# A change to a kernel

A Trainium2 kernel in raw Bass. Each change is traced through the code before it is run; then its result is given, and at the end why.

## The inputs

From the reference program:

~~~python
kernel_name = 'mk_xattn_ffn_d2_seqx_r4_9eacf6'
~~~

The reference program's inputs, by name, type and shape:

~~~text
x: float32 [8, 100, 256]
ctx_768: float32 [8, 361, 192]
mask_BxS2_bf1: bool [8, 361]
L0_xattn_Wq: float32 [256, 256]
L0_xattn_bq: float32 [256]
L0_xattn_Wk: float32 [192, 256]
L0_xattn_bk: float32 [256]
L0_xattn_Wv: float32 [192, 256]
L0_xattn_bv: float32 [256]
L0_xattn_Wo: float32 [256, 256]
L0_xattn_bo: float32 [256]
L0_ffn_Wg: float32 [256, 8]
L0_ffn_bg: float32 [8]
L0_ffn_W1: float32 [8, 256, 1024]
L0_ffn_b1: float32 [8, 1024]
L0_ffn_W2: float32 [8, 1024, 256]
L0_ffn_b2: float32 [8, 256]
L1_xattn_g_norm: float32 [256]
L1_xattn_Wq: float32 [256, 512]
L1_xattn_Wkv: float32 [192, 1024]
L1_xattn_null_kv: float32 [2, 64]
L1_xattn_q_scale: float32 [64]
L1_xattn_k_scale: float32 [64]
L1_xattn_Wo: float32 [512, 256]
L1_xattn_g_out: float32 [256]
L1_ffn_router_w: float32 [64, 256]
L1_ffn_e_bias: float32 [64]
L1_ffn_Wg: float32 [64, 256, 128]
L1_ffn_Wu: float32 [64, 256, 128]
L1_ffn_Wd: float32 [64, 128, 256]
L1_ffn_SWg: float32 [256, 256]
L1_ffn_SWu: float32 [256, 256]
L1_ffn_SWd: float32 [256, 256]
~~~

## The kernel

This version passes the check below. Parts that the changes do not touch are left out, as marked.

~~~python
import numpy as np
import concourse.bass as bass
from concourse import mybir
F32 = mybir.dt.float32
F32R = mybir.dt.float32r
I32 = mybir.dt.int32
U32 = mybir.dt.uint32
U8 = mybir.dt.uint8
ACT = mybir.ActivationFunctionType
ALU = mybir.AluOpType
AX = mybir.AxisListType
P = 128
# ... lines 13 to 18 stand in the diff
SCALE0 = 16 ** -0.5
LOOK = 3
AHEAD = 2
NPB = 4
SLOT_V = 3 * 512
def build(nc, a):
    sb = nc.alloc_sbuf_tensor
    sem = nc.alloc_semaphore
    psum = nc.alloc_psum_tensor("psum", [P, 8, 512], F32)
    x = sb("x", [NQ, B + 1, D], F32)
    ident = sb("ident", [P, P], F32)
# ... lines 30 to 36 left out
    kT_all = sb("kT_all", [P, 4 * (B + 1) * (NKV + 1)], F32)
# ... lines 38 to 41 left out
    qm_at = nc.sbuf_base
# ... lines 43 to 45 left out
    probs = sb("probs", [NQ, NPB, 2, NKV + 1], F32)
    negmax = sb("negmax", [NQ, NPB, 2], F32)
    sums = sb("sums", [NQ, 2, 16], F32)
    inv_sums = sb("inv_sums", [NQ, 16], F32)
    probsT = [sb("probsT0", [P, 3, 2 * NQ], F32)]
    probsT1_at = nc.sbuf_base
    probsT.append(sb("probsT1", [P, 3, 2 * NQ], F32))
# ... lines 53 to 59 stand in the diff
        "q (c n) -> q c n", c=2)]
    CTX0 = B + 1
    xn = sb("xn", [NQ, D], F32)
    xnT = sb("xnT", [P, 2, NQ], F32)
# ... lines 64 to 70 left out
    wk0 = wk0[0:DCC]
    wv0 = wv0[0:DCC + 1]
# ... lines 73 to 81 left out
    vals_arena = v_all[:, :, :, :].rearrange("p b t n -> p (b t n)")
    def carve(arena, at, shape):
        n = int(np.prod(shape))
        view = arena[:, at[0]:at[0] + n]
        at[0] += n
        names = " ".join("abc"[:len(shape)])
        return view.rearrange(f"p ({names}) -> p {names}", **{k: v for k, v in zip("abc", shape)})
    def carve_r(name, base, at, shape):
        n = int(np.prod(shape))
        view = nc.alloc_sbuf_tensor_at(name, [P, n], F32R, offset=base + 4 * at[0])[:, :]
        at[0] += n
# ... lines 93 to 95 left out
    w1_e = [carve(vals_arena, at_v, (2, H0)) for _ in range(2)]
    w2_e = [carve(vals_arena, at_v, (HC, D)) for _ in range(2)]
# ... lines 98 to 109 left out
    earlier = sb("earlier", [NQ, NQ], F32)
# ... lines 111 to 126 left out
    xs_dram = nc.dram_tensor("xs_dram", [(NBLK + 2) * P, D], F32, kind="Internal").ap()
    ys_dram = nc.dram_tensor("ys_dram", [NBLK * P, D], F32, kind="Internal").ap()
    HD1, SCALE1 = 64, 8.0
# ... lines 130 to 147 stand in the diff
    mask_bias = [flat(ctx_nat[p])[0:NQ, 0:NKV + 1] for p in range(2)]
    wo1 = sb("wo1", [P, 4, D], F32)
    g_norm = sb("g_norm", [NQ, D], F32)
# ... lines 151 to 154 left out
    mask_u8 = sb("mask_u8", [NQ, B + 1, NKV], U8)
# ... lines 156 to 185 left out
    stage_arena = nc.alloc_sbuf_tensor_at("stage_arena", [P, 3136], F32, offset=qm_at)[:, :]
# ... lines 187 to 193 left out
    we = [carve(vals_arena, at_v, (WALL,)) for _ in range(2)]
    we_high = [carve_r(f"we_high{p}", vals_at, at_v, (WALL,)) for p in range(2)]
    we_low = [carve_r(f"we_low{p}", vals_at, at_v, (WALL,)) for p in range(2)]
    h1T = carve(vals_arena, at_v, (B * NQ,))
    h1_high = [carve_r(f"h1_high{p}", vals_at, at_v, (B * NQ,)) for p in range(2)]
    group2 = vals_arena[0:NQ, at_v[0]:at_v[0] + 4 * B * G1 * 4].rearrange("q (k n) -> q k n", k=4)
    h1_low = [carve_r(f"h1_low{p}", vals_at, at_v, (B * NQ,)) for p in range(2)]
    coef = carve(vals_arena, at_v, (B, E1))[0:NQ]
    work2 = carve(vals_arena, at_v, (B, E1))[0:NQ]
    iota64 = sb("iota64", [E1, E1], F32)
    e_col = sb("e_col", [E1, 1], F32)
    group_sum = carve(vals_arena, at_v, (B, G1))[0:NQ]
    group_kept = carve(vals_arena, at_v, (B, G1))[0:NQ]
    top8 = carve(vals_arena, at_v, (B, 8))[0:NQ]
    weight_sum = sb("weight_sum", [NQ, B], F32)
    taken = carve(vals_arena, at_v, (E1,))[0:NQ]
    used = sb("used", [E1, 4], F32)
    place = carve(vals_arena, at_v, (E1,))[0:E1]
# ... lines 212 to 221 left out
    ctx_loaded = [sem(f"ctx_loaded{p}") for p in range(2)]
    ctxT_in_psum, ctxT_ready = sem("ctxT_in_psum"), sem("ctxT_ready")
# ... lines 224 to 231 left out
    xs_scattered = sem("xs_scattered")
# ... lines 233 to 245 left out
    w1x_high, w1x_split = sem("w1x_high"), sem("w1x_split")
    ctxT_split = sem("ctxT_split")
    const1_loaded = sem("const1_loaded")
    w1x_loaded = sem("w1x_loaded")
# ... lines 250 to 254 left out
    v1_in_psum = sem("v1_in_psum")
# ... lines 256 to 269 left out
    k1_in_psum = sem("k1_in_psum")
# ... lines 271 to 302 left out
    class Attn0:
        def __init__(s):
            s.kT = kT_all[:, 0:2 * B * NKV].rearrange("p (c n) -> p c n", c=2)
# ... lines 306 to 322 left out
    NK1 = NKV + 1
    class Attn1:
        def __init__(s):
# ... lines 326 to 337 left out
            s.tokT_in_psum = sem("L1_tokT_in_psum")
            s.tokT_ready = sem("L1_tokT_ready")
            s.projected = sem("L1_projected")
            s.added = sem("L1_added")
# ... lines 342 to 347 stand in the diff
    q_ps = psum[:, 7, 0:2 * NQ].rearrange("p (c n) -> p c n", c=2)
    xnT1_ps = psum[:, 7, 0:2 * NQ].rearrange("p (c n) -> p c n", c=2)
    k1_ps = psum[:, 2:5, :]
    v1_ps = [psum[:, k, :] for k in (5, 6, 5)]
    q1_ps = psum[:, 7, :]
    score_ps = [psum[:, 2 * k:2 * k + 2, :] for k in range(2)]
    pT_ps = psum[:, 4:6, :].rearrange("p a (t n) -> p (a t) n", t=2)[:, 0:3, 0:2 * NQ]
    o_ps = psum[:, 6, 0:4 * NQ].rearrange("p (g n) -> p g n", g=4)
    y_ps = psum[:, 7, :]
    rows = [P, P, TAIL]
    rows1 = [P, P, TAIL + 1]
    def sp_load0(sp):
        sp.dma_start(x[:, 1:B + 1, :], a["x"].rearrange("b q d -> q b d")).then_inc(x_loaded, 16)
        sp_ctx(sp, 0, 0)
        for dst, src in (
            (wk0[:, :, :], a["L0_xattn_Wk"].rearrange("(c p) n -> p c n", p=DCC)),
            (wv0[0:DCC, :, :], a["L0_xattn_Wv"].rearrange("(c p) n -> p c n", p=DCC)),
            (wv0[DCC:DCC + 1, 1, :], a["L0_xattn_bv"].rearrange("(o n) -> o n", o=1)),
# ... lines 366 to 368 left out
        ):
            sp.dma_start(dst, src, allow_slow_non_contiguous=True).then_inc(w0_loaded, 16)
        sp_ctx(sp, 1, 1)
        for dst, src in (
            (wo0[:, :, :], a["L0_xattn_Wo"].rearrange("(c p) n -> p c n", p=P)),
            (bo0_rows, a["L0_xattn_bo"].rearrange("(o n) -> o n", o=1).broadcast_to([NQ, D])),
        ):
# ... lines 376 to 384 stand in the diff
                sp.wait_ge(ctxT_in_psum, 2 * i + p - 1)
                sp_ctx(sp, 2 * i + p, p)
        sp.wait_ge(ctxT_in_psum, B - 1)
        sp.sem_inc(ctx_loaded[0], 32)
    def pool_consts(pool):
        nc.gpsimd.memset(ident[:, :], 0.0).then_inc(consts_ready, 1)
# ... lines 391 to 394 left out
        for p in range(2):
            nc.gpsimd.memset(ctxT0[p][DCC:DCC + 1], 1.0).then_inc(consts_ready, 1)
            pool.wait_ge(consts_ready, 5 + p)
        nc.gpsimd.affine_select(out=ident[:, :], in_=ident[:, :], compare_op=ALU.not_equal, fill=1.0, base=0,
# ... lines 399 to 430 left out
    def dve_project0(dve):
# ... lines 432 to 439 left out
        with dve.Fori(0, B) as b:
            nc.vector.tensor_scalar(xn[:, :], x[:, b + 1, :], mv[:, b, 0:1], rstd[:, bass.ds(b, 1)], ALU.subtract, ALU.mult
# ... lines 442 to 445 left out
            nc.vector.tensor_copy(
                v_all[:, b, 0:FULL, :].rearrange("p t (h e) -> p (t h) e", e=32)[:, :, 0:16],
                v_ps[:, 0:FULL, :].rearrange("p t (h e) -> p (t h) e", e=16)).then_inc(v_stored, 1)
            nc.vector.tensor_copy(
                v_all[0:TAIL, b, FULL, :].rearrange("p (h e) -> p h e", e=32)[:, :, 0:16],
                v_ps[0:TAIL, FULL, :].rearrange("p (h e) -> p h e", e=16)).then_inc(v_stored, 1)
    def pe_project0(pe):
        pe.wait_ge(consts_ready, N_FIRST)
        def transpose_ctx(p, loaded):
            pe.wait_ge(ctx_loaded[p], loaded)
            for c in range(2):
                for t in range(3):
                    last = nc.tensor.transpose(ctxT_ps[:, c, t * P:t * P + rows[t]],
                                               ctx_nat[p][0:rows[t], t, c * DCC:(c + 1) * DCC],
                                               ident[0:rows[t], 0:rows[t]])
# ... lines 461 to 463 left out
        with pe.Fori(0, B // 2) as i:
            for p in range(2):
                b = 2 * i + p
                pe.wait_ge(ctxT_ready, b + 1)
                for m in range(2):
                    for c in range(2):
                        last = nc.tensor.matmul(k_ps[:, m, :], wk0[:, c, m * P:(m + 1) * P], ctxT0[p][0:DCC, c, :],
# ... lines 471 to 473 left out
                for c in range(2):
                    last = nc.tensor.transpose(xnT_ps[:, c, :], xn[:, c * P:(c + 1) * P], ident[0:NQ, 0:NQ])
# ... lines 476 to 478 left out
                for t in range(3):
                    for c in range(2):
                        last = nc.tensor.matmul(v_ps[0:rows[t], t, :], ctxT0[p][0:DCC + c, c, t * P:t * P + rows[t]],
                                                wv0[0:DCC + c, c, :], start=(c == 0), stop=(c == 1))
# ... lines 483 to 489 left out
    def act_project0(act):
# ... lines 491 to 496 left out
        def take_ctx(n, p):
            act.wait_ge(ctxT_in_psum, n + 1)
            nc.scalar.activation(ctxT0[p][0:DCC], ctxT_ps, ACT.Copy).then_inc(ctxT_ready, 1)
        take_ctx(0, 0)
        with act.Fori(0, B // 2) as i:
            for p in range(2):
                b = 2 * i + p
                act.wait_ge(k_in_psum, b + 1)
                for m in range(2):
                    nc.scalar.activation(A0.kT[:, m, bass.ds(b * NKV, NKV)], k_ps[:, m, :], ACT.Identity,
# ... lines 507 to 525 left out
    def pe_attend0(pe):
        def scores(m):
# ... lines 528 to 530 left out
            for strip, r in heads:
                at = slice(32 * strip, 32 * strip + 32)
                last = nc.tensor.matmul(psum[0:NQ, strip, 0:NKV], q0_all[at, r, c, b * NQ:(b + 1) * NQ],
                                        A0.kT[at, c, b * NKV:(b + 1) * NKV], start=True, stop=True)
            last.then_inc(A0.scores_ready, 1)
        def transposes(n):
# ... lines 537 to 539 left out
            for t in range(3):
                for hh in range(2):
                    last = nc.tensor.transpose(pT_ps[0:rows[t], t, hh * NQ:(hh + 1) * NQ],
                                               probs[:, n % NPB, hh, t * P:t * P + rows[t]], ident[0:NQ, 0:NQ])
            last.then_inc(A0.transposed, 1)
        def weighted(m):
# ... lines 546 to 549 left out
            for t in range(3):
                for strip, r in heads:
                    h = head0(c, strip, r)
                    at = 32 * (h % 4)
                    last = nc.tensor.matmul(o_ps[at:at + 32, h // 4, :], v_all[0:rows[t], b, t, 32 * h:32 * h + 32],
                                            probsT0[(2 * m + strip // 2) % 4][0:rows[t], t,
# ... lines 556 to 559 left out
        def finish_transpose(b):
            pe.wait_ge(A0.out_taken, b + 1)
            for g in range(4):
                last = nc.tensor.transpose(y_ps[0:NQ, g * P:(g + 1) * P], oT[:, g, :], ident[:, :])
            last.then_inc(A0.tok_ready, 1)
        def finish_transpose_back(b):
            pe.wait_ge(A0.normalised, b + 1)
            for c in range(2):
                last = nc.tensor.transpose(y_ps[:, c * NQ:(c + 1) * NQ], o_tok[:, c * P:(c + 1) * P],
                                           ident[0:NQ, 0:NQ])
# ... lines 570 to 591 left out
    def act_attend0(act):
        def exps(n):
            act.wait_ge(A0.clamped, 2 * n + 2)
            for hh in range(2):
                row = probs[:, n % NPB, hh, 0:NKV]
                last = nc.scalar.activation(row, row, ACT.Exp, bias=negmax[:, n % NPB, hh:hh + 1])
            last.then_inc(A0.exp_done, 1)
        def take(n):
            act.wait_ge(A0.transposed, n + 1)
            nc.scalar.activation(probsT0[n % 4][:, 0:FULL, :], pT_ps[:, 0:FULL, :], ACT.Copy).then_inc(A0.probsT_ready, 1)
        def take_tail(n):
            nc.scalar.activation(probsT0[n % 4][0:TAIL, FULL, :], pT_ps[0:TAIL, FULL, :], ACT.Copy
                                 ).then_inc(A0.probsT_ready, 1)
        def finish_take(b):
            act.wait_ge(A0.attended, b + 1)
            nc.scalar.activation(oT[:, :, :], o_ps, ACT.Copy).then_inc(A0.out_taken, 1)
        def finish_takeT(b):
            act.wait_ge(A0.tokT_in_psum, b + 1)
            nc.scalar.activation(o_tokT[:, 0:2, :], y_ps[:, 0:2 * NQ].rearrange("p (c n) -> p c n", c=2), ACT.Copy
# ... lines 611 to 629 left out
    def pool_attend0(pool):
        for n in range(2 * M0):
# ... lines 632 to 634 left out
            pair = probs[:, n % NPB, :, 0:NKV]
            nc.gpsimd.tensor_scalar(pair, pair, CLAMP, -CLAMP, ALU.min, ALU.max).then_inc(A0.clamped, 1)
    def dve_attend0(dve):
        def clip(n):
# ... lines 639 to 641 left out
            for hh in range(2):
                last = nc.vector.tensor_scalar(probs[:, n % NPB, hh, 0:NKV], psum[0:NQ, n % 2 * 2 + hh, 0:NKV], -CLAMP, None,
                                               ALU.max, ALU.max, accum_out=row_top[:, n % NPB, hh:hh + 1])
            last.then_inc(A0.clipped, 1)
        def take_tail(n):
            dve.wait_ge(A0.transposed, n + 1)
            nc.vector.tensor_copy(probsT0[n % 4][0:TAIL, FULL, :], pT_ps[0:TAIL, FULL, :]).then_inc(A0.probsT_ready, 1)
# ... lines 649 to 678 left out
    xnT_all_ps = [psum[:, k, 0:4 * NQ].rearrange("p (b c n) -> p b c n", b=2, c=2) for k in range(4)]
    logits_ps = psum[0:NQ, 4, 0:B * E0].rearrange("p (b e) -> p b e", b=B)
    ranks_ps = psum[0:NQ, 5, 0:B * E0].rearrange("p (b e) -> p b e", b=B)
    totals_ps = psum[:, 6, 0:B * E0].rearrange("p (b e) -> p b e", b=B)
    xsT_ps = psum[:, 0, 0:2 * P].rearrange("p (c n) -> p c n", c=2)
    b1_ps = psum[:, 1, 0:E0 * HC]
    hid_ps = [psum[:, 2 + k, :].rearrange("p (m n) -> p m n", m=4) for k in range(2)]
    ys_ps = psum[:, 6, 0:D]
# ... lines 687 to 708 left out
    def normalise0(b):
        nc.vector.tensor_scalar(xn_all[:, b, :], x[:, b + 1, :], mv[:, b, 0:1], rstd[:, b:b + 1], ALU.subtract,
# ... lines 711 to 724 left out
    def dve_gate(dve):
# ... lines 726 to 747 left out
        nc.vector.tensor_tensor(logits[:, :, :], logits[:, :, :], top, ALU.subtract).then_inc(g_centred, 1)
# ... lines 749 to 765 left out
        before = route_a[:, :].rearrange("p (b e k) -> p b e k", b=B, e=E0)
# ... lines 767 to 776 left out
    def act_gate(act):
        act.wait_ge(ln_stats, 2 * B)
        nc.scalar.activation(std[:, B - 1:B], mv[:, B - 1:B, 1], ACT.Sqrt, bias=eps_col[0:NQ, :]).then_inc(ln_std, 1)
        for k in range(B // 2):
            act.wait_ge(xnT_in_psum, B + 2 * k + 2)
            nc.scalar.activation(xnT0[:, :, 2 * k * NQ:2 * (k + 1) * NQ].rearrange("p c (b n) -> p b c n", b=2),
                                 xnT_all_ps[k], ACT.Copy).then_inc(xnT_ready, 2)
        act.wait_ge(g_centred, 1)
        nc.scalar.activation(logits[:, :, :], logits[:, :, :], ACT.Exp).then_inc(g_exp, 1)
    def pe_gate(pe):
        pe.wait_ge(gate_loaded, 32)
        pe.wait_ge(A0.added, B)
        for b in range(B):
            pe.wait_ge(xn_ready, B + b + 1)
            for c in range(2):
                last = nc.tensor.transpose(xnT_all_ps[b // 2][:, b % 2, c, :], xn_all[:, b, c * P:(c + 1) * P],
                                           ident[0:NQ, 0:NQ])
# ... lines 794 to 803 left out
    def pool_dispatch(pool):
        pool.wait_ge(slots_ready, 2)
        pool.wait_ge(xn_ready, 2 * B)
        pool.wait_ge(xs_cleared, 32)
        for b in range(B):
            nc.gpsimd.indirect_dma_start(
                out=xs_dram, out_offset=bass.IndirectOffsetOnAxis(ap=slot[:, b:b + 1], axis=0),
# ... lines 811 to 818 stand in the diff
        def gather(b):
            nc.gpsimd.indirect_dma_start(
                out=y_tok[:, b % 2, :], out_offset=None, in_=ys_dram,
                in_offset=bass.IndirectOffsetOnAxis(ap=slot[:, b:b + 1], axis=0)).then_inc(y_gathered[b % 2], 16)
# ... lines 823 to 831 left out
    def each_block(e, run):
        def within(n):
            return nc.s_assert_within(n, 0, NBLK - 1, skip_runtime_bounds_check_because=
                                      "all experts take NBLK blocks at most")
# ... lines 836 to 847 left out
    def sp_experts(sp):
# ... lines 849 to 851 left out
        def load(e, p):
            sp.dma_start(w1_e[p], a["L0_ffn_W1"].rearrange("e (c q) h -> q (e c) h", q=P)[:, bass.ds(2 * e, 2), :]
                         ).then_inc(w1_loaded[p], 16)
            sp.dma_start(w2_e[p], a["L0_ffn_W2"].rearrange("e (m q) d -> q (e m) d", q=P)[:, bass.ds(HC * e, HC), :]
                         ).then_inc(w2_loaded[p], 16)
        def block(n, i, p, first):
            if first:
                with sp.If(i > 0 if p == 0 else i < E0 // 2 - 1):
                    sp.wait_ge(expert_begun, 2 * i + p + 1)
                    load(nc.s_assert_within(2 * i + p + 1, 1, E0 - 1, skip_runtime_bounds_check_because=
                                            "after the last expert there is none to load"), 1 - p)
            sp.wait_ge(ys_ready, n + 2)
            sp.dma_start(ys_dram[bass.ds(n * P, P), :], ys_rows).then_inc(ys_stored, 16)
        load(0, 0)
# ... lines 866 to 877 stand in the diff
            pe.wait_ge(xs_loaded, 16 * n + 16)
            for c in range(2):
                last = nc.tensor.transpose(xsT_ps[:, c, :], xs_rows[:, c * P:(c + 1) * P], ident[:, :])
            last.then_inc(rows_used, 1)
# ... lines 882 to 904 left out
        pe.wait_ge(ctxT_split, 1)
        pe.sem_inc(ys_ready, 1)
        pe.wait_ge(biases_loaded, 32)
        nc.tensor.transpose(b1_ps, b1_rows[:, :], ident[0:E0 * HC, 0:E0 * HC]).then_inc(b1_in_psum, 1)
        take_rows(0)
        each_block(pe, block)
    def take_ctx1(act, n, p, first=False):
# ... lines 912 to 919 stand in the diff
        def block(n, i, p, first):
            if first:
                act.wait_ge(b1_ready, 2 * i + p + 2)
# ... lines 923 to 958 left out
    def sp_load1(sp):
        for dst, src in (
# ... lines 961 to 963 left out
            (mask_u8[:, 0:B, :], a["mask_BxS2_bf1"].rearrange("(o b) n -> o b n", o=1).broadcast_to([NQ, B, NKV])),
            (mask_u8[:, B, :], a["mask_BxS2_bf1"][0:1, :].broadcast_to([NQ, NKV])),
            (null_row[:, :], a["L1_xattn_null_kv"][0:1, :].broadcast_to([P, HD1])),
        ):
            sp.dma_start(dst, src).then_inc(const1_loaded, 16)
        for half in range(2):
            rows64 = slice(half * HD1, (half + 1) * HD1)
            for col, src in (
# ... lines 972 to 974 left out
            ):
                sp.dma_start(col[rows64, :], src.rearrange("(d o) -> d o", o=1), allow_slow_non_contiguous=True
                             ).then_inc(const1_loaded, 16)
    N_CONST1 = 12
# ... lines 979 to 995 stand in the diff
                         a["L1_xattn_null_kv"][1:2, :].unsqueeze(1).broadcast_to([1, B, HD1])).then_inc(null_v_stored, 16)
# ... lines 997 to 1005 stand in the diff
        pool.wait_ge(consts_ready, N_CONSTS + N_MOE_CONSTS + 2)
        pool.wait_ge(const1_loaded, 16 * N_CONST1)
        nc.gpsimd.memset(flt_max[:, :], FLT_MAX).then_inc(mask_null, 1)
        nc.gpsimd.tensor_scalar(q1_scale[:, :], q1_scale[:, :], q_scale_col[:, 0:1], k_scale_col[:, 0:1], ALU.mult,
                                ALU.mult).then_inc(consts_ready, 1)
    def pool_mask_clear(pool):
        pool.wait_ge(ctxT_in_psum, CTX0 + B + 1)
        for p in range(2):
            nc.gpsimd.memset(mask_bias[p][:, NKV:NKV + 1], 0.0).then_inc(mask_null, 1)
    def act_mask_bias(act, b, p):
# ... lines 1016 to 1022 stand in the diff
        for k, (w, high, low) in enumerate(((wk1, wk1_high, wk1_low), (wv1, wv1_high, wv1_low))):
            pool.wait_ge(w1x_high, k + 1)
            nc.gpsimd.tensor_tensor(low, w, high.bitcast(F32), ALU.subtract).then_inc(w1x_split, 1)
    def dve_project1(dve):
# ... lines 1027 to 1036 left out
        nc.vector.tensor_copy(
            A1.kT.rearrange("p c (b n) -> p c b n", n=NK1)[:, :, :, NKV],
# ... lines 1039 to 1047 left out
        with dve.Fori(0, B // 2) as i:
            for p in range(2):
# ... lines 1050 to 1068 left out
                chain(nc.vector.tensor_scalar(y_row, y_row, mv[:, 0, 0:1], rstd[:, 0:1], ALU.subtract, ALU.mult))
# ... lines 1070 to 1076 left out
                chain(nc.vector.tensor_scalar(y_row, y_row, mv[:, 0, 0:1], rstd[:, 0:1], ALU.subtract, ALU.mult))
# ... lines 1078 to 1082 left out
                nc.vector.tensor_reduce(key_ss[:, 0:FULL, :], k_tok_full.rearrange("p t (h e) -> p t h e", e=HD1),
                                        AX.X, ALU.add).then_inc(k1_ss, 1)
                dve.wait_ge(k1_squared, 2 * b + 2)
                nc.vector.tensor_reduce(key_ss[0:TAIL, FULL, :], heads(k_tok[FULL][0:TAIL, :]), AX.X, ALU.add
# ... lines 1087 to 1089 left out
                for t in range(3):
                    nc.vector.tensor_tensor(heads(k_tok[t][0:rows[t], :]), heads(k1_ps[0:rows[t], t, :]),
                                            each[0:rows[t], t], ALU.mult).then_inc(k1_scaled, 1)
                dve.wait_ge(q1_squared, b + 1)
                nc.vector.tensor_reduce(q_ss[:, :], heads(o_tok[:, :]), AX.X, ALU.add).then_inc(q1_ss, 1)
                invert(q_ss[:, :], q1_norm, b, q1_inv)
                nc.vector.tensor_tensor(heads(o_tok[:, :]), heads(q1_ps[0:NQ, :]),
                                        q_ss[:, :].unsqueeze(2).broadcast_to([NQ, 8, HD1]), ALU.mult
                                        ).then_inc(q1_scaled, 1)
# ... lines 1099 to 1110 stand in the diff
                b = 2 * i + p
                pe.wait_ge(ctxT_split, b + 1)
                for t in range(3):
                    pe.wait_ge(kT1_stored, 3 * b + t + 1)
                    last = times(p, k1_ps[0:rows[t], t, :], t, wk1_high, wk1_low)
                last.then_inc(k1_in_psum, 1)
                def values(t):
                    times(p, v1_ps[t][0:rows[t], :], t, wv1_high, wv1_low).then_inc(v1_in_psum, 1)
                pe.wait_ge(experts_taken, 1)
                transpose_ctx1(pe, 1 - p, 32 * i + 32 * (p + 1))
                values(0)
                pe.wait_ge(xn_ready, 2 * B + b + 1)
                pe.wait_ge(qT1_stored, b + 1)
                for c in range(2):
                    last = nc.tensor.transpose(xnT1_ps[:, c, :], xn[:, c * P:(c + 1) * P], ident[0:NQ, 0:NQ])
                last.then_inc(xnT_in_psum, 1)
                pe.wait_ge(xnT_ready, 2 * B + b + 1)
                for c in range(2):
                    last = nc.tensor.matmul(q1_ps[0:NQ, :], xnT[:, c, :], wq1[:, c, :], start=(c == 0), stop=(c == 1))
                last.then_inc(q1_in_psum, 1)
                values(1)
                pe.wait_ge(v1_stored, 3 * b + 1)
                values(2)
                for t in range(3):
                    pe.wait_ge(k1_scaled, 3 * b + t + 1)
                    for c in range(4):
                        last = nc.tensor.transpose(k1_ps[:, t, c * P:c * P + rows[t]],
                                                   k_tok[t][0:rows[t], c * P:(c + 1) * P], ident[0:rows[t], 0:rows[t]])
                    last.then_inc(kT1_in_psum, 1)
                pe.wait_ge(q1_scaled, b + 1)
                for c in range(4):
                    last = nc.tensor.transpose(q1_ps[:, c * NQ:(c + 1) * NQ], o_tok[:, c * P:(c + 1) * P],
                                               ident[0:NQ, 0:NQ])
                last.then_inc(qT1_in_psum, 1)
    def act_project1(act):
        def keep_v(b, t):
            act.wait_ge(v1_in_psum, 3 * b + t + 1)
            nc.scalar.activation(v_all[0:rows[t], b, t, :], v1_ps[t][0:rows[t], :], ACT.Copy).then_inc(v1_stored, 1)
# ... lines 1149 to 1155 left out
        with act.Fori(0, B // 2) as i:
            for p in range(2):
# ... lines 1158 to 1161 left out
                act.wait_ge(k1_in_psum, b + 1)
                nc.scalar.activation(k_tok_full, k1_ps[:, 0:FULL, :], ACT.Square).then_inc(k1_squared, 1)
                nc.scalar.activation(k_tok[FULL][0:TAIL, :], k1_ps[0:TAIL, FULL, :], ACT.Square).then_inc(k1_squared, 1)
# ... lines 1165 to 1174 left out
                for t in range(3):
                    act.wait_ge(kT1_in_psum, 3 * b + t + 1)
                    nc.scalar.activation(A1.kT[:, :, bass.ds(b * NK1 + t * P, rows[t])],
                                         k1_ps[:, t, :].rearrange("p (c n) -> p c n", c=4)[:, :, 0:rows[t]], ACT.Copy
                                         ).then_inc(kT1_stored, 1)
                act.wait_ge(qT1_in_psum, b + 1)
                nc.scalar.activation(A1.qT[:, :, bass.ds(b * NQ, NQ)],
                                     q1_ps[:, 0:4 * NQ].rearrange("p (c n) -> p c n", c=4), ACT.Copy,
# ... lines 1183 to 1185 left out
    def pe_attend1(pe):
        def scores(n):
# ... lines 1188 to 1190 left out
            for hh in range(2):
                at = slice(HD1 * hh, HD1 * hh + HD1)
                last = nc.tensor.matmul(score_ps[n % 2][0:NQ, hh, 0:NK1], A1.qT[at, s, b * NQ:(b + 1) * NQ],
                                        A1.kT[at, s, b * NK1:(b + 1) * NK1], start=True, stop=True)
            last.then_inc(A1.scores_ready, 1)
        def transposes(n):
            pe.wait_ge(A1.exp_done, n + 1)
            for t in range(3):
                for hh in range(2):
                    last = nc.tensor.transpose(pT_ps[0:rows1[t], t, hh * NQ:(hh + 1) * NQ],
                                               probs[:, n % NPB, hh, t * P:t * P + rows1[t]], ident[0:NQ, 0:NQ])
            last.then_inc(A1.transposed, 1)
        def weighted(n):
# ... lines 1204 to 1207 left out
            for t in range(3):
                for hh in range(2):
                    at = slice(HD1 * hh, HD1 * hh + HD1)
                    h = 2 * s + hh
                    last = nc.tensor.matmul(o_ps[at, s, :], v_all[0:rows1[t], b, t, HD1 * h:HD1 * h + HD1],
# ... lines 1213 to 1216 left out
        def finish_transpose(b):
# ... lines 1218 to 1220 left out
            for g in range(4):
                last = nc.tensor.transpose(y_ps[0:NQ, g * P:(g + 1) * P], oT[:, g, :], ident[:, :])
            last.then_inc(A1.tok_ready, 1)
        def finish_transpose_back(b):
            pe.wait_ge(A1.normalised, b + 1)
            for c in range(4):
                last = nc.tensor.transpose(y_ps[:, c * NQ:(c + 1) * NQ], o_tok[:, c * P:(c + 1) * P],
                                           ident[0:NQ, 0:NQ])
# ... lines 1229 to 1247 left out
    def act_attend1(act):
# ... lines 1249 to 1258 left out
        def take(n):
            act.wait_ge(A1.transposed, n + 1)
            nc.scalar.activation(probsT[n % 2][:, 0:FULL, :], pT_ps[:, 0:FULL, :], ACT.Copy)
            nc.scalar.activation(probsT[n % 2][0:rows1[2], FULL, :], pT_ps[0:rows1[2], FULL, :], ACT.Copy
                                 ).then_inc(A1.probsT_ready, 1)
        def finish_take(b):
            act.wait_ge(A1.attended, b + 1)
            nc.scalar.activation(oT[:, :, :], o_ps, ACT.Copy).then_inc(A1.out_taken, 1)
        def finish_takeT(b):
            act.wait_ge(A1.tokT_in_psum, b + 1)
            nc.scalar.activation(o_tokT[:, :, :], y_ps[:, 0:4 * NQ].rearrange("p (c n) -> p c n", c=4), ACT.Copy
# ... lines 1270 to 1337 left out
    def centre1(b):
        mark(nc.vector.scalar_tensor_tensor(z_all[:, b + 1, :], z_all[:, b + 1, :], mv[:, b, 0:1], g_out[:, :],
                                            ALU.subtract, ALU.mult))
# ... lines 1341 to 1366 left out
    def dve_add1(dve):
# ... lines 1368 to 1384 left out
        for k, half in enumerate(HALVES):
            dve.wait_ge(ln_std, N_STD1 + 3 + k)
            cols = slice(half[0], half[-1] + 1)
            step(dve, nc.vector.reciprocal(rstd[:, cols], std[:, cols]))
            for b in half:
                nc.vector.tensor_scalar(z_all[:, b + 1, :], x[:, b + 1, :], mv[:, b, 0:1], rstd[:, b:b + 1], ALU.subtract,
                                        ALU.mult).then_inc(xn_ready, 1)
    def act_add1(act):
        act.wait_ge(ln_stats, 5 * B)
        nc.scalar.activation(std[:, B - 1:B], mv[:, B - 1:B, 1], ACT.Sqrt, bias=eps_col[0:NQ, :]).then_inc(ln_std, 1)
        for k in range(2):
            cols = slice(k * B // 2, (k + 1) * B // 2)
            act.wait_ge(ln_stats, 5 * B + (k + 1) * B // 2)
            nc.scalar.activation(std[:, cols], mv[:, cols, 1], ACT.Sqrt, bias=eps_col[0:NQ, :]).then_inc(ln_std, 1)
    gu_ps = [psum[:, k, 0:HT] for k in range(4)]
    yT_ps = [psum[:, 4 + k, 0:HT] for k in range(4)]
    coefT_ps = [psum[0:E1, 5, 0:5 * NQ], psum[0:E1, 6, 0:(B - 5) * NQ]]
    r_logits_ps = psum[0:NQ, 4, :].rearrange("q (b e) -> q b e", b=B)
    r_wT_ps = psum[:, 6, 0:2 * E1].rearrange("p (c e) -> p c e", c=2)
    r_count_ps = psum[0:E1, 7, 0:1]
    r_before_ps = psum[0:E1, 7, 8:9]
    r_total_ps = psum[0:E1, 7, 16:17]
    r_list_ps = psum[0:1, 7, 64:64 + E1]
    sh_y_ps = [psum[0:NQ, k, :].rearrange("q (b d) -> q b d", b=2) for k in range(4)]
# ... lines 1409 to 1413 left out
    def sp_load_ffn1(sp):
        sp.wait_ge(v1_stored, 3 * B)
        sp.wait_ge(ctxT_split, B + 1)
# ... lines 1417 to 1421 left out
    def sp_experts1(sp):
        def load(i, p):
            n = 2 * i + p
            e = sp.value_load(expert_list[0:1, bass.ds(n, 1)], min_val=0, max_val=E1 - 1)
            sp.wait_ge(we_split, 4 * i + p + 3)
            for at, name in ((0, "Wg"), (2 * H1, "Wu")):
                sp.dma_start(we[p][:, at:at + 2 * H1].rearrange("q (c h) -> q c h", c=2),
                             a["L1_ffn_" + name].rearrange("e (c q) h -> q (e c) h", q=P)[
                                 :, bass.ds(2 * e, 2), :]).then_inc(we_loaded[p], 16)
            sp.dma_start(we[p][:, WGU:WALL], a["L1_ffn_Wd"].rearrange("e q d -> (e q) d")[
                bass.ds(e * H1, H1), :]).then_inc(we_loaded[p], 16)
# ... lines 1433 to 1469 left out
    def pe_shared(pe):
# ... lines 1471 to 1487 left out
        for b in range(B):
# ... lines 1489 to 1496 left out
            if b == 5:
                pe.wait_ge(route_step, 5)
                for bb in range(B):
                    at = bb % 5 * NQ
                    last = nc.tensor.transpose(coefT_ps[bb // 5][:, at:at + NQ], coef[:, bb, :], ident[0:NQ, 0:NQ])
                last.then_inc(route_sums, 1)
    def act_shared(act):
        act.wait_ge(r_wT_in_psum, 1)
        nc.scalar.activation(routerT, r_wT_ps, ACT.Copy).then_inc(r_wT_ready, 1)
        for k in range(B // 2):
            act.wait_ge(xnT_in_psum, 3 * B + 2 * k + 2)
            nc.scalar.activation(xnT_all[:, :, 2 * k * NQ:2 * (k + 1) * NQ].rearrange("p c (b n) -> p b c n", b=2),
                                 xnT_all_ps[k], ACT.Copy).then_inc(xnT_ready, 2)
        act.wait_ge(xnT_ready, 4 * B)
        nc.scalar.activation(xT_high, xnT_all, ACT.Copy).then_inc(x_high_ready, 1)
        act.wait_ge(gate_logits, 2 * B)
        nc.scalar.activation(scores1, r_logits_ps, ACT.Sigmoid).then_inc(r_scores, 1)
        for m in range(2):
            for half in range(2):
# ... lines 1516 to 1521 left out
                nc.scalar.activation(sh_u[half], gu_ps[2 * half + 1], ACT.Copy).then_inc(sh_u_taken, 1)
        act.wait_ge(sh_h_ready, 4)
        act.wait_ge(route_sums, 4)
        for k, cols in enumerate((slice(0, 5 * NQ), slice(5 * NQ, B * NQ))):
            nc.scalar.activation(coefT[:, cols], coefT_ps[k], ACT.Copy).then_inc(coefT_taken, 1)
        act.wait_ge(coefT_taken, 2)
        act.dma_start(coefT_dram, coefT).then_inc(coefT_stored, 16)
    def pool_shared(pool):
        pool.wait_ge(x_high_ready, 1)
        nc.gpsimd.tensor_tensor(xT_low, xnT_all, xT_high.bitcast(F32), ALU.subtract).then_inc(x_low_ready, 1)
# ... lines 1532 to 1538 left out
    def dve_route1(dve):
# ... lines 1540 to 1546 left out
        high, low = grid(0, 4), grid(1, 4)
        nc.vector.tensor_tensor(high, eights[:, :, 0:4], eights[:, :, 4:8], ALU.max)
        step(dve, nc.vector.tensor_tensor(low, eights[:, :, 0:4], eights[:, :, 4:8], ALU.min))
        for n, to in ((2, 2), (1, 0)):
# ... lines 1551 to 1556 left out
            high, low = top, second
# ... lines 1558 to 1597 left out
    def pe_experts1(pe):
# ... lines 1599 to 1606 left out
        def gate_up(i, p):
            n = 2 * i + p
            pe.wait_ge(we_split, 4 * i + p + 1 + 4)
            for half in range(2):
                tok = slice(half * HT, (half + 1) * HT)
                pe.wait_ge(h1_full, 2 * n + half + 1)
                for k in range(2):
                    for c in range(2):
                        col = slice((2 * k + c) * H1, (2 * k + c + 1) * H1)
                        ps = gu_ps[2 * half + k]
# ... lines 1617 to 1620 left out
        def down(i, p):
            n = 2 * i + p
            pe.wait_ge(we_split, 4 * i + 2 + p + 1 + 4)
            for half in range(2):
                pe.wait_ge(h1_ready, 2 * n + half + 1 + 2)
                tok = slice(half * HT, (half + 1) * HT)
                for c in range(2):
                    col = slice(WGU + c * P, WGU + (c + 1) * P)
                    ps = yT_ps[2 * half + c]
# ... lines 1630 to 1654 left out
    def act_experts1(act):
        def split_gate_up(i, p):
            act.wait_ge(we_loaded[p], 48 * i + 48)
            act.wait_ge(gu_in_psum, 4 * (2 * i + p) + 4)
            nc.scalar.activation(we_high[p][:, 0:WGU], we[p][:, 0:WGU], ACT.Copy).then_inc(we_high_ready, 1)
        def split_down(i, p):
            act.wait_ge(y1_in_psum, 4 * (2 * i + p) + 4)
            nc.scalar.activation(we_high[p][:, WGU:WALL], we[p][:, WGU:WALL], ACT.Copy).then_inc(we_high_ready, 1)
        def hidden(i, p):
# ... lines 1664 to 1668 left out
            for half in range(2):
                act.wait_ge(h1_full, 2 * n + half + 1 + 2)
                tok = slice(half * HT, (half + 1) * HT)
                nc.scalar.activation(h1_high[p][:, tok], h1T[:, tok], ACT.Copy).then_inc(h1_high_ready, 1)
# ... lines 1673 to 1720 left out
    def dve_experts1(dve):
# ... lines 1722 to 1733 left out
        for k in range(4):
            dve.wait_ge(sh_y_in_psum, k + 1)
            two = x[:, 2 * k + 1:2 * k + 3, :]
            nc.vector.tensor_tensor(two, two, sh_y_ps[k], ALU.add).then_inc(sh_added, 1)
# ... lines 1738 to 1749 left out
        for k in range(4):
            dve.wait_ge(out_in_psum, k + 1)
            two = x[:, 2 * k + 1:2 * k + 3, :]
            nc.vector.tensor_tensor(two, two, sh_y_ps[k], ALU.add).then_inc(x_final, 1)
    with nc.Block() as block:
# ... lines 1755 to 1810 left out
        def _(pe):
# ... lines 1812 to 1826 left out
            pe.wait_ge(ctxT_split, B + 1)
# ... lines 1828 to 1852 left out
~~~

## The check

Each version is built for the chip and then run in the instruction-level simulator with its race detector on. The run must end, and the outputs must be finite and agree with the reference within bounds. A version can fail by a data race, a semaphore race, a deadlock, NaN or inf, wrong values, a read of memory that it has not written, or a refusal by the build. The simulator fills memory that was never written with NaN and refuses most reads of bytes that still belong to an earlier tile.

## Change 1, to the kernel above

~~~diff
--- before.py
+++ after.py
@@ -13,6 +13,7 @@
 B, NQ, D = 8, 100, 256
 NKV, DC = 361, 192
 DCC = DC // 2
+DREST = DC - 128
 FULL, TAIL = 2, NKV - 2 * P
 EPS = 1e-5
 CLAMP = 10000.0
@@ -53,7 +54,7 @@
     oT = sb("oT", [P, 4, NQ], F32)
     o_tok = sb("o_tok", [NQ, 512], F32)
     o_tokT = sb("o_tokT", [P, 4, NQ], F32)
-    ctx_nat = [sb(f"ctx_nat{p}", [P, 3, DC], F32) for p in range(2)]
+    ctx_nat = [sb(f"ctx_nat{p}", [P, 3, 2 * P], F32) for p in range(2)]
     ctxT_at = nc.sbuf_base
     ctxT = sb("ctxT", [DCC + 1, 2, NKV], F32)
     ctxT0 = [ctxT[:, :, :], probs[0:DCC + 1].rearrange("q a b n -> q (a b n)")[:, 0:2 * NKV].rearrange(
@@ -130,18 +131,18 @@
     FLT_MAX = float(np.finfo(np.float32).max)
     flat = lambda t: t[:, :, :].rearrange("p a b -> p (a b)")
     two = lambda v: v[:, 0:1024].rearrange("p (c n) -> p c n", c=2)
-    wk1, wv1 = (two(vals_arena[:, 6 * SLOT_V + k * 1024:])[0:DCC] for k in range(2))
+    wk1, wv1 = (two(vals_arena[:, 6 * SLOT_V + k * 1024:]) for k in range(2))
     wk1_high, wk1_low, wv1_high, wv1_low = (
-        two(nc.alloc_sbuf_tensor_at(n, [DCC, 1024], F32R, offset=qm_at + 4 * 1024 * k)[:, :])
+        two(nc.alloc_sbuf_tensor_at(n, [P, 1024], F32R, offset=qm_at + 4 * 1024 * k)[:, :])
         for k, n in enumerate(("wk1_high", "wk1_low", "wv1_high", "wv1_low")))
-    ctxT_full = nc.alloc_sbuf_tensor_at("ctxT_full", [DCC, 2, NKV], F32, offset=qm_at + 4 * 1024 * 4)
+    ctxT_full = nc.alloc_sbuf_tensor_at("ctxT_full", [P, 2, NKV], F32, offset=qm_at + 4 * 1024 * 4)
     wq1 = two(early[:, :])
     k_tok_full = early[:, 1024:2048].rearrange("p (t n) -> p t n", t=2)
     k_tok = [k_tok_full[:, 0, :], k_tok_full[:, 1, :], flat(probsT[0])[:, 0:512]]
     probs_row = probs[:, :, :, :].rearrange("q a b n -> q (a b n)")
     y_tok = probs_row[:, 0:2 * D].rearrange("q (p d) -> q p d", p=2)
     y_row = probs_row[:, 2 * D:3 * D]
-    ctxT_high, ctxT_low = ([nc.alloc_sbuf_tensor_at(f"ctxT_{n}{p}", [DCC, 2, NKV], F32R, offset=at[p])
+    ctxT_high, ctxT_low = ([nc.alloc_sbuf_tensor_at(f"ctxT_{n}{p}", [P, 2, NKV], F32R, offset=at[p])
                             for p in range(2)] for n, at in (
         ("high", (ctxT_at, probs_at + 4 * (3 * D + 2 * (NKV + 3)))),
         ("low", (probs_at + 4 * 3 * D, probsT1_at))))
@@ -342,6 +343,7 @@
             s.stats_ready = sem("L1_stats_ready")
     A1 = Attn1()
     ctxT_ps = psum[0:DCC, 0:2, 0:NKV]
+    ctxT1_ps = psum[:, 0:2, 0:NKV]
     k_ps = psum[:, 2:4, 0:NKV]
     v_ps = psum[:, 4:6, :].rearrange("p a (t n) -> p (a t) n", t=2)
     xnT_ps = psum[:, 6, 0:2 * NQ].rearrange("p (c n) -> p c n", c=2)
@@ -376,9 +378,15 @@
             sp.dma_start(dst, src).then_inc(wo0_loaded, 16)
     def sp_ctx(sp, b, p):
         src = a["ctx_768"][b]
-        sp.dma_start(ctx_nat[p][:, 0:FULL, :], src[0:FULL * P, :].rearrange("(t p) d -> p t d", p=P)
+        sp.dma_start(ctx_nat[p][:, 0:FULL, 0:DC], src[0:FULL * P, :].rearrange("(t p) d -> p t d", p=P)
                      ).then_inc(ctx_loaded[p], 16)
-        sp.dma_start(ctx_nat[p][0:TAIL, FULL, :], src[FULL * P:NKV, :]).then_inc(ctx_loaded[p], 16)
+        sp.dma_start(ctx_nat[p][0:TAIL, FULL, 0:DC], src[FULL * P:NKV, :]).then_inc(ctx_loaded[p], 16)
+    def sp_ctx1(sp, b, p):
+        sp_ctx(sp, b, p)
+        src = a["ctx_768"][b][:, P:DC]
+        sp.dma_start(ctx_nat[p][:, 0:FULL, DC:2 * P], src[0:FULL * P, :].rearrange("(t p) d -> p t d", p=P)
+                     ).then_inc(ctx_loaded[p], 16)
+        sp.dma_start(ctx_nat[p][0:TAIL, FULL, DC:2 * P], src[FULL * P:NKV, :]).then_inc(ctx_loaded[p], 16)
     def sp_project0(sp):
         with sp.Fori(1, B // 2) as i:
             for p in range(2):
@@ -811,8 +819,10 @@
                 in_=xn_all[:, b, :], in_offset=None).then_inc(xs_scattered, 16)
     def split_ctx1(pool, n, p):
         pool.wait_ge(ctxT_ready, n)
-        nc.gpsimd.tensor_tensor(ctxT_low[p][:, :, :], ctxT_full[:, :, :], ctxT_high[p][:, :, :].bitcast(F32), ALU.subtract
-                                ).then_inc(ctxT_split, 1)
+        nc.gpsimd.tensor_tensor(ctxT_low[p][:, 0, :], ctxT_full[:, 0, :], ctxT_high[p][:, 0, :].bitcast(F32),
+                                ALU.subtract)
+        rest = ctxT_high[p][DREST:P, 1, :]
+        nc.gpsimd.tensor_tensor(rest, ctxT_full[DREST:P, 1, :], rest.bitcast(F32), ALU.subtract).then_inc(ctxT_split, 1)
     def pool_project1(pool):
         pool.wait_ge(ys_stored, 16 * all_blocks(pool) + 16)
         nc.gpsimd.tensor_tensor(pool_turn[:, :], ones_row[0:1, 0:1], ones_row[0:1, 0:1], ALU.mult)
@@ -866,12 +876,11 @@
         load(1, 1)
         each_block(sp, block)
     def transpose_ctx1(pe, p, loaded):
-        pe.wait_ge(ctx_loaded[p], 32 * (B // 2 + 1 - p) + loaded)
-        for c in range(2):
-            for t in range(3):
-                last = nc.tensor.transpose(ctxT_ps[:, c, t * P:t * P + rows[t]],
-                                           ctx_nat[p][0:rows[t], t, c * DCC:(c + 1) * DCC],
-                                           ident[0:rows[t], 0:rows[t]])
+        pe.wait_ge(ctx_loaded[p], 32 * (B // 2 + 1 - p) + 2 * loaded)
+        for t in range(3):
+            cols = slice(t * P, t * P + rows[t])
+            nc.tensor.transpose(ctxT1_ps[:, 0, cols], ctx_nat[p][0:rows[t], t, 0:P], ident[0:rows[t], 0:rows[t]])
+            last = nc.tensor.transpose(ctxT1_ps[:, 1, cols], ctx_nat[p][0:rows[t], t, P:2 * P], ident[0:rows[t], 0:rows[t]])
         last.then_inc(ctxT_in_psum, 1)
     def pe_experts(pe):
         def take_rows(n):
@@ -912,8 +921,8 @@
         act.wait_ge(ctxT_in_psum, n)
         if not first:
             act.wait_ge(ctxT_split, n - 1 - CTX0)
-        nc.scalar.activation(ctxT_full[:, :, :], ctxT_ps, ACT.Copy)
-        nc.scalar.activation(ctxT_high[p][:, :, :], ctxT_ps, ACT.Copy).then_inc(ctxT_ready, 1)
+        nc.scalar.activation(ctxT_full[:, :, :], ctxT1_ps, ACT.Copy)
+        nc.scalar.activation(ctxT_high[p][:, :, :], ctxT1_ps, ACT.Copy).then_inc(ctxT_ready, 1)
     def act_experts(act):
         def load_rows(n):
             act.dma_start(xs_rows, xs_dram[bass.ds(n * P, P), :]).then_inc(xs_loaded, 16)
@@ -979,17 +988,14 @@
     def sp_load1_weights(sp):
         sp.wait_ge(A0.added, B)
         for p in range(2):
-            sp_ctx(sp, p, p)
-        wkv = a["L1_xattn_Wkv"].rearrange("(c p) n -> p c n", p=DCC)
-        sp.dma_start(wk1, wkv[:, :, 0:512]).then_inc(w1x_loaded, 16)
-        sp.dma_start(wv1, wkv[:, :, 512:1024]).then_inc(w1x_loaded, 16)
+            sp_ctx1(sp, p, p)
+        for w, at in ((wk1, 0), (wv1, 512)):
+            src = a["L1_xattn_Wkv"][:, at:at + 512]
+            sp.dma_start(w[:, 0, :], src[0:P, :]).then_inc(w1x_loaded, 16)
+            for k in range(2):
+                sp.dma_start(w[k * DREST:(k + 1) * DREST, 1, :], src[P:DC, :]).then_inc(w1x_loaded, 16)
         sp.dma_start(wq1, a["L1_xattn_Wq"].rearrange("(c p) n -> p c n", p=P)).then_inc(w1x_loaded, 16)
     def sp_project1(sp):
-        def load(b, p):
-            src = a["ctx_768"][b]
-            sp.dma_start(ctx_nat[p][:, 0:FULL, :], src[0:FULL * P, :].rearrange("(t p) d -> p t d", p=P)
-                         ).then_inc(ctx_loaded[p], 16)
-            sp.dma_start(ctx_nat[p][0:TAIL, FULL, :], src[FULL * P:NKV, :]).then_inc(ctx_loaded[p], 16)
         sp.wait_ge(ys_stored, 16 * all_blocks(sp) + 16)
         for h in range(8):
             sp.dma_start(v_all[TAIL:TAIL + 1, :, FULL, h * HD1:(h + 1) * HD1],
@@ -997,9 +1003,9 @@
         with sp.Fori(1, B // 2) as i:
             for p in range(2):
                 sp.wait_ge(ctxT_in_psum, CTX0 + 2 * i + p - 1)
-                sp_ctx(sp, 2 * i + p, p)
+                sp_ctx1(sp, 2 * i + p, p)
         sp.wait_ge(ctxT_in_psum, CTX0 + B - 1)
-        sp_ctx(sp, 0, 0)
+        sp_ctx1(sp, 0, 0)
     def pool_consts1(pool):
         nc.gpsimd.memset(q1_scale[:, :], -SCALE1).then_inc(consts_ready, 1)
         nc.gpsimd.memset(key_ss[:, :, :], 1.0).then_inc(consts_ready, 1)
@@ -1016,7 +1022,7 @@
         nc.scalar.activation(mask_bias[p][:, 0:NKV], mask_u8[:, b, :], ACT.Identity, bias=flt_max[:, 0:1],
                              scale=-FLT_MAX).then_inc(mask_ready, 1)
     def act_split_weights1(act):
-        act.wait_ge(w1x_loaded, 48)
+        act.wait_ge(w1x_loaded, 16 * 7)
         nc.scalar.activation(wk1_high, wk1, ACT.Copy).then_inc(w1x_high, 1)
         nc.scalar.activation(wv1_high, wv1, ACT.Copy).then_inc(w1x_high, 1)
     def pool_split_weights1(pool):
@@ -1099,12 +1105,12 @@
     X2_STEPS = 12
     def pe_project1(pe):
         def times(p, ps, t, high, low):
-            for c in range(2):
-                cols = slice(t * P, t * P + rows[t])
-                nc.tensor.matmul(ps, ctxT_high[p][:, c, cols], high[:, c, :], start=(c == 0), stop=False)
-                nc.tensor.matmul(ps, ctxT_high[p][:, c, cols], low[:, c, :], start=False, stop=False)
-                last = nc.tensor.matmul(ps, ctxT_low[p][:, c, cols], high[:, c, :], start=False, stop=(c == 1))
-            return last
+            cols = slice(t * P, t * P + rows[t])
+            nc.tensor.matmul(ps, ctxT_high[p][:, 0, cols], high[:, 0, :], start=True, stop=False)
+            nc.tensor.matmul(ps, ctxT_high[p][:, 0, cols], low[:, 0, :], start=False, stop=False)
+            nc.tensor.matmul(ps, ctxT_low[p][:, 0, cols], high[:, 0, :], start=False, stop=False)
+            nc.tensor.matmul(ps, ctxT_high[p][:, 1, cols], high[:, 1, :], start=False, stop=False)
+            return nc.tensor.matmul(ps, ctxT_high[p][0:DREST, 1, cols], low[0:DREST, 1, :], start=False, stop=True)
         pe.wait_ge(w1x_split, 2)
         with pe.Fori(0, B // 2) as i:
             for p in range(2):
~~~

### Trace

1. The hunks in order.
   - DREST = 192 - 128 = 64.
   - `ctx_nat` rows widen from 192 to 256 floats.
   - `wk1`, `wv1`, their high/low pairs, `ctxT_full`, `ctxT_high` and `ctxT_low` go from 96 to 128 partitions.
   - `ctxT1_ps` is PSUM banks 0 and 1 on 128 partitions.
   - `sp_ctx` writes columns 0:DC, and `sp_ctx1` adds two DMAs into columns 192:256.
   - `split_ctx1` becomes two Pool instructions, the second in place on `ctxT_high[p][64:128, 1]`.
   - `transpose_ctx1` uses chunks 0:128 and 128:256 and waits for twice `loaded`.
   - `take_ctx1` reads `ctxT1_ps`.
   - The weight load becomes seven DMAs, awaited as 16 * 7.
   - `sp_project1` loses an inner `load` that the printed lines do not call.
   - `times` goes from six matmuls to five.

2. Arithmetic of the new layout. Columns 128:192 and 192:256 of `ctx_nat` both hold context features 128..191. Transposing P:2P puts them on partitions 0:64 and again on 64:128 of chunk 1. ACT copies both halves to `ctxT_high[p][:, 1, :]`, and Pool then replaces partitions 64:128 with full minus high. Chunk 1 is therefore [high; low] of the same 64 features. The weight chunk 1 is loaded for k = 0 and 1, so both halves hold Wkv rows 128:192. The product `ctxT_high[:, 1] * high[:, 1]` gives high*high plus low*high. The last matmul, on 0:DREST, adds high*low. Chunk 0 has the usual three products. Nothing is missing except low*low, which was absent before too.

3. Does the product read anything unwritten? `ctxT_low[p][:, 1, :]` is no longer written, and `times` reads only `ctxT_low[p][:, 0, cols]`. The transposes read rows 0:128, 0:128 and 0:105 with 256 columns; `sp_ctx1` fills columns 0:192 and 192:256 of exactly those rows. Weight partitions 64:128 of chunk 1 are filled by k = 1. All reads are covered.

4. Context semaphore. Layer 0 leaves `ctx_loaded[0]` at 4 * 32 + 32 = 160 and `ctx_loaded[1]` at 128. The wait base `32 * (B // 2 + 1 - p)` gives 160 and 128. Each layer 1 load adds 64. At i = 0, p = 0, buffer 1 needs 128 + 64, its first load. At i = 0, p = 1, buffer 0 needs 160 + 128, its second. At i = 1, p = 0, buffer 1 needs 128 + 128, its second. At i = 3, p = 1, buffer 0 needs 160 + 320, its fifth, which is the closing `sp_ctx1(sp, 0, 0)`. The first call is in an omitted line; an argument of 32 would fit. Reloads wait on `ctxT_in_psum`, so two loads of one buffer do not share the count in flight. The totals agree.

5. Weight semaphore: two weights times three DMAs plus `wq1` is seven, 112, and `act.wait_ge(w1x_loaded, 16 * 7)` needs every one. Any PE use of `wq1` in `pe_project1` follows `pe.wait_ge(w1x_split, 2)`, which comes after that wait through ACT and Pool.

6. Can the in-place Pool write race? Pool waits for `ctxT_ready`, after ACT wrote the high copy. PE starts batch b after `pe.wait_ge(ctxT_split, b + 1)`, raised by the in-place instruction. ACT refills only after `act.wait_ge(ctxT_split, n - 1 - CTX0)`, so `ctxT_full` is free. The first Pool instruction carries no increment: the Trainium skill's GPSIMD page has each core in FIFO order and completion needing all eight cores, so the second one's completion covers each core's earlier share. The two touch different chunks, so no core reads another's result. Starts at partition 64 match in all operands. The reuse of `ctxT_high[p]` against older PE reads depends on the order already needed for ACT's rewrite.

7. Overlays by size. `probs` has 4 * 2 * 362 = 2896 floats; `ctxT_low0` starts at 768 and ends at 1490, `ctxT_high1` runs 1496..2218, and `y_tok` and `y_row` stop at 768. `ctxT_low1` now writes 361 floats at `probsT1`, inside its 600. `ctxT_high0` is 722 floats, the size of `ctxT`. The SBUF page's partition-free offsets, and a reservation that spans all 128 partitions, make partitions 96..127 part of the same allocations. `mask_bias` takes flat floats 0:362 of a 768-float row after `pool_mask_clear`'s wait. Growth is 2 * 768 = 1536 bytes; the total cannot be formed.

8. PSUM: banks 0 and 1 gain quadrant 3. The other printed users of these banks (`xnT_all_ps`, `xsT_ps`, `b1_ps` and score tiles among them) already overlapped quadrants 0 to 2, so their ordering applies. Each transpose output is at most 128 columns, and chunk stride is one bank.

9. Partitions 96..127 of `vals_arena`: does anything live only there? `wk1` covers floats 9216..10240 and `wv1` 10240..11264. The null-value DMA writes `v_all[TAIL:TAIL + 1, :, FULL, ...]`, partition 105. For b = 6 that is floats 6 * 1536 + 1024 = 10240..10752, exactly `wv1[105, 0, :]`. With 96 partitions there was no overlap; now there is one. (b = 7 starts at 11776, clear.)

10. Is that DMA after the reads of `wv1`? SP first waits `ys_stored, 16 * all_blocks(sp) + 16`. PE runs `pe.wait_ge(ctxT_split, 1)` before its expert blocks, then raises `ys_ready`; SP's stores need `ys_ready, n + 2`. So the null row comes after Pool's first `split_ctx1`. If `pool_split_weights1` precedes that on Pool, its read of `wv1` and, through `w1x_high`, ACT's read are both done. If it is queued later, the DMA is unordered with the `wv1` read. The call order is in the omitted block body, so the overlap is a real new dependence without a printed defect.

11. Operands: float32r outputs from ACT and Pool with float32 inputs were used before; the K = 128 and K = 64 matmuls start at partition 0. Start is set only on the first of five, stop on the last.

12. Weighing: algebra, counts and the split ordering hold in the printed lines. The riskiest access is the null-row DMA on `wv1[105]`; the chain of `pe.wait_ge(ctxT_split, 1)` into `ys_stored` closes it provided the weights are split first on Pool. The forecast is a pass, with a data race as the main alternative.

Verdict before the run: it passes the check (chance of passing: 66 in 100).

### Result

The version failed with a data race.

~~~text
RaceCondition: Serialization hazard (Pool instruction with Q7 core 4 reading SBUF partitions 64-79 then Pool instruction with Q7 core 0 reading SBUF partitions 64-79): the earlier instruction completes at semaphore $131 >= 128 and engine Pool has only waited for $131 >= 0 when the current instruction issues; two Q7 cores both reading, or both writing, the same 16 SBUF partitions at the same time can corrupt data and hang the Pool engine (seen on trn2 hardware). Make the Pool engine wait for the earlier instruction's completion before it issues the current one.
Earlier instruction:
I-919 :  PL DMACopy out=[dt.float32@xs_dram_set:[[256, 2048], [1, 256]]] in=[dt.float32@kT_all_set+1792:[[13032, 100], [1, 256]], dt.uint32@slot_set+7:[[8, 100], [1, 1]], R[Pool_last_index_917]] queue=qPoolDynamic mode=Copy oob_is_err=True cce_op=AluOpType.bypass single_packet=False ant_dge_precooked=False  update:S[xs_scattered]+=16
Current instruction:
I-922 :  PL TensorTensor out=[dt.float32r@ctxT_high0_54_set+46569:[[722, 64], [1, 361]]] in=[dt.float32@ctxT_full_53_set+46569:[[722, 64], [1, 361]], dt.float32@ctxT_high0_54_set+46569:[[722, 64], [1, 361]]] op=AluOpType.subtract  update:S[ctxT_split]++1
~~~

## Trying a fix

The earlier instruction is the last `xs_scattered` DMA of `pool_dispatch`, whose core 4 reads `slot` partitions 64-79. It completes at 8 * 16 = 128; Pool has waited for 0. The current one is the in-place `rest` subtract. Change 1 starts it at partition DREST = 64, and Pool cores are counted from the operand's start, so core 0 reads 64-79. Step 6 missed this. The full-height subtract just before `rest`, and the one of the next batch, meet `rest` on the same partitions. Waits would be needed on both sides, so starting `rest` at 0 is simpler: chunk 1 becomes [low; high]. The last matmul must then include the upper half; all 128 partitions do. Steps 9 and 10 also leave the null row on `wv1[105]` unordered if the weights are split late.

~~~diff
--- before.py
+++ after.py
@@ -820,8 +820,8 @@
     def split_ctx1(pool, n, p):
         pool.wait_ge(ctxT_ready, n)
+        rest = ctxT_high[p][0:DREST, 1, :]
+        nc.gpsimd.tensor_tensor(rest, ctxT_full[0:DREST, 1, :], rest.bitcast(F32), ALU.subtract)
         nc.gpsimd.tensor_tensor(ctxT_low[p][:, 0, :], ctxT_full[:, 0, :], ctxT_high[p][:, 0, :].bitcast(F32),
-                                ALU.subtract)
-        rest = ctxT_high[p][DREST:P, 1, :]
-        nc.gpsimd.tensor_tensor(rest, ctxT_full[DREST:P, 1, :], rest.bitcast(F32), ALU.subtract).then_inc(ctxT_split, 1)
+                                ALU.subtract).then_inc(ctxT_split, 1)
     def pool_project1(pool):
         pool.wait_ge(ys_stored, 16 * all_blocks(pool) + 16)
@@ -997,4 +997,5 @@
         sp.dma_start(wq1, a["L1_xattn_Wq"].rearrange("(c p) n -> p c n", p=P)).then_inc(w1x_loaded, 16)
     def sp_project1(sp):
+        sp.wait_ge(w1x_split, 2)
         sp.wait_ge(ys_stored, 16 * all_blocks(sp) + 16)
         for h in range(8):
@@ -1111,5 +1112,5 @@
             nc.tensor.matmul(ps, ctxT_low[p][:, 0, cols], high[:, 0, :], start=False, stop=False)
             nc.tensor.matmul(ps, ctxT_high[p][:, 1, cols], high[:, 1, :], start=False, stop=False)
-            return nc.tensor.matmul(ps, ctxT_high[p][0:DREST, 1, cols], low[0:DREST, 1, :], start=False, stop=True)
+            return nc.tensor.matmul(ps, ctxT_high[p][:, 1, cols], low[:, 1, :], start=False, stop=True)
         pe.wait_ge(w1x_split, 2)
         with pe.Fori(0, B // 2) as i:
~~~

Both subtracts start at partition 0, so each Q7 core keeps its own 16 partitions; the full-height one comes last and its increment covers every core. The last matmul adds (high + low) * low, which only brings in the missing low*low term. The new SP wait needs nothing that SP issues later in the printed lines, since `w1x_split` comes through ACT and Pool from the seven `w1x_loaded` DMAs of `sp_load1_weights`. An omitted user of partitions 96..127 remains the risk. Chance of passing: 80 in 100.

The patched version passed the check.

The run confirms the repair in the simulator; the patched version was not run on a chip. It cures the fault: `rest` starts at partition 0, and the five matmuls and the doubled chunk 1 stay. It gives up only the layout [high; low] and the 64-row last matmul. The try goes too far where it asks for a wait between `rest` and the subtract of the next batch: ACT waits for `ctxT_split`, which `rest` raised, before it refills and raises `ctxT_ready`, and Pool waits for that, so the next subtract already follows the completion of `rest`. The full-height subtract just before `rest` has no such wait. The `w1x_split` wait rests on an unprinted Pool order and was not tested alone, so its need is not proven.

## Why change 1 failed

The rule comes from the message: two Pool instructions whose different Q7 cores both read, or both write, the same 16 partitions need a wait on the earlier one's completion. The wait on `ctxT_ready` says nothing about the scatters. Before the change the single subtraction into `ctxT_low[p][:, :, :]` started at partition 0, so each core met its own 16 partitions, in its own order. That hazard is real on trn2: corruption or a Pool hang is possible.

The trace in hindsight. Step 6 went wrong. It wrote "Starts at partition 64 match in all operands" and "no core reads another's result", both true, but it asked only about data dependence, never which core touches which partitions. The slice `DREST:P` and the eight scatters of `pool_dispatch` were both printed, and FIFO order within a core orders nothing between two cores.

Steps 9 and 10 recount correctly: b = 6 covers floats 10240 to 10752, on partition 105 of `wv1`. Step 10's "without a printed defect" rested on an unprinted Pool order. In the patched version `sp.wait_ge(w1x_split, 2)` orders the reads of `wv1` ahead of that DMA whatever the Pool order is. The failing run stopped at the Pool hazard, so it does not show whether that version would also race there.

Step 12 was false where it said that the split ordering holds in the printed lines, and it named the null-row DMA as the riskiest access when the fault lay in `split_ctx1`.

To carry over. When a change makes a Pool instruction start at a partition other than 0, map its Q7 cores from that start. Then check it against the Pool instructions before and after it, indirect DMAs included: where different cores both read, or both write, the same 16 partitions, the later instruction must be ordered after the completion of the earlier one, by a wait of Pool that covers it, by a chain of waits that leads to one, or by an explicit drain of Pool.
